# Re-timing of the hi/lo splits of x and of the stack copies around diagonal blocks, with late sync-queue work carried into the next block

A Trainium2 kernel in raw Bass, reviewed for correctness before it was run.

## The reference

~~~python
import numpy as np
import jax
import jax.numpy as jnp
def _softmax(x, axis=-1):
    return jax.nn.softmax(x, axis=axis)
def _gelu(x):
    return jax.nn.gelu(x, approximate=True)
def _silu(x):
    return jax.nn.silu(x)
def _sigmoid(x):
    return jax.nn.sigmoid(x)
def _layernorm(x, axis=-1, eps=1e-05):
    m = jnp.mean(x, axis=axis, keepdims=True)
    v = jnp.var(x, axis=axis, keepdims=True)
    return (x - m) / jnp.sqrt(v + eps)
def _scatter_add(tgt, idx, src, axis=0):
    return tgt.at[idx].add(src)
def _segment_sum(src, seg, n):
    return jax.ops.segment_sum(src, seg, n)
kernel_name = 'mk_rec_standalone_d1_rec_r8_e64205'
def setup_inputs(seed: int=0):
    np.random.seed(seed)
    _w = jnp.asarray
    def _rec_inputs():
        import jax
        import jax.numpy as jnp
        _rk = jax.random.key(seed)
        r_inputs = -0.000718957 + 1.00057 * jax.random.normal(jax.random.fold_in(_rk, 1), (2048, 40, 64), jnp.float32)
        return r_inputs
    r_inputs = _rec_inputs()
    def _L0_rec_setup():
        import jax, jax.numpy as jnp
        import numpy as np
        B, N, E = (1024, 40, 64)
        P = N * (N - 1) // 2
        def _pair_indices(n):
            row, col = ([], [])
            for i in range(n - 1):
                for j in range(i + 1, n):
                    row.append(i)
                    col.append(j)
            return (np.asarray(row), np.asarray(col))
        key = jax.random.key(seed)
        k1, k2 = jax.random.split(key)
        inputs = jax.random.normal(k1, (B, N, E), dtype=jnp.float32)
        std = float(np.sqrt(2.0 / (E + E)))
        param = jax.random.normal(k2, (E, P, E), dtype=jnp.float32) * std
        return {'inputs': inputs, 'param': param}
    _L0_rec_all = _L0_rec_setup()
    _L0_rec_in = {k: v for k, v in _L0_rec_all.items() if k in ('param',)}
    del _L0_rec_all
    return {'r_inputs': r_inputs, 'L0_rec_param': _L0_rec_in['param']}
def reference(r_inputs, L0_rec_param):
    import jax
    import jax.numpy as jnp
    def _L0_rec_ref(inputs, param):
        import jax, jax.numpy as jnp
        import numpy as np
        B, N, E = (1024, 40, 64)
        P = N * (N - 1) // 2
        def _pair_indices(n):
            row, col = ([], [])
            for i in range(n - 1):
                for j in range(i + 1, n):
                    row.append(i)
                    col.append(j)
            return (np.asarray(row), np.asarray(col))
        n = inputs.shape[1]
        rowidx, colidx = _pair_indices(n)
        p = inputs[:, rowidx]
        q = inputs[:, colidx]
        out = jnp.einsum('bie,fie,bif->bi', p, param, q)
        return out[:, None, :]
    y = _L0_rec_ref(r_inputs, L0_rec_param)
    return y
_drawn_inputs = setup_inputs
def setup_inputs(seed=0):
    import zlib
    import numpy as np
    out = dict(_drawn_inputs(seed))
    spreads = {}
    factors = {}
    for name, (base, spread) in spreads.items():
        noise = np.random.default_rng([zlib.crc32(name.encode()), seed]).standard_normal(out[name].shape)
        drawn = base * np.exp(spread * noise) if base else spread * noise
        out[name] = jnp.asarray(drawn.astype(out[name].dtype))
    for name, factor in factors.items():
        out[name] = (out[name] * factor).astype(out[name].dtype)
    return out
~~~

## The kernel before

This version passed the check below.

~~~python
from contextlib import ExitStack
import concourse.bass as bass
from concourse import mybir
from concourse.alu_op_type import AluOpType as ALU
F32 = mybir.dt.float32
F32R = mybir.dt.float32r
ACT = mybir.ActivationFunctionType
P = 128
BLK = 8
NJ = BLK // 2
BANK = 512
HALF = 1024
NC = HALF // BANK
LAST = [(2, 6), (3, 7)]
RECT = ([(j, d) for j in range(NJ) for d in range(2)]
        + [(j, d) for j in range(NJ) for d in range(2, BLK) if (j, d) not in LAST] + LAST)
DIAG = [(0, 1), (0, 2), (0, 3), (0, 4), (0, 5), (0, 6), (0, 7), (1, 4), (1, 3), (1, 6), (1, 5), (1, 7),
        (2, 5), (2, 7)] + LAST
def last_use(units, what, value):
    return max([s for s, u in enumerate(units) if u[what] == value], default=-1)
def build(nc, x, w, out):
    B, N, E = x.shape
    NPAIR = w.shape[1]
    assert E * 2 == P and N % BLK == 0 and B % HALF == 0 and NPAIR == N * (N - 1) // 2
    ROWS = N // BLK
    HALVES = B // HALF
    WJ = BLK * 2 * E
    ND = 3
    NG = -(-NPAIR // P)
    def pair(n, m):
        return n * (2 * N - n - 1) // 2 + m - n - 1
    UR, UD = len(RECT), len(DIAG)
    def row_of(half, mb):
        return half * ROWS + ROWS - 1 - mb
    def first_block(half, mb):
        return half * ROWS * (ROWS + 1) // 2 + sum(r + 1 for r in range(mb + 1, ROWS))
    def first_unit(half, mb):
        return sum(first_unit_rows(r) for _ in range(half) for r in range(ROWS)) + sum(
            first_unit_rows(r) for r in range(mb + 1, ROWS))
    def first_unit_rows(r):
        return r * UR + UD
    NK = first_block(HALVES, ROWS - 1)
    tasks, slot_tasks = [], {}
    def add_tasks(place, new):
        for i, t in new:
            slot_tasks.setdefault((place, i), []).append(len(tasks))
            tasks.append(t)
    def x_tasks(xb, half):
        return [("x", xb, half, c, j) for c in range(NC) for j in range(NJ)]
    low = {g: min(m // BLK for n in range(N) for m in range(n + 1, N) if pair(n, m) // P == g) for g in range(NG)}
    def done_groups(half, mb):
        return [(g, half) for g in sorted(low, reverse=True) if low[g] == mb]
    add_tasks("start", [(0, t) for t in x_tasks(ROWS - 1, 0) + x_tasks(ROWS - 2, 0)])
    for half in range(HALVES):
        new = [t for xb in (range(ROWS - 3, -1, -1) if half == 0 else [0]) for t in x_tasks(xb, half)]
        pace = min(1.0, len(new) / (UR - 3)) if half == 0 else 1.0
        add_tasks(("first", half), [(2 + int(i / pace), t) for i, t in enumerate(new)])
        done = done_groups(half - 1, 1) + done_groups(half - 1, 0) if half else []
        for at, (g, h) in zip((15, UR - 3), done):
            add_tasks(("first", half), [(at + c, ("out", g, h, c, 0)) for c in range(NC)])
        for mb in range(ROWS - 1, -1, -1):
            new = x_tasks(mb + 1, half + 1) if mb + 1 < ROWS and half + 1 < HALVES else []
            add_tasks(("diag", half, mb), [(i + 1, t) for i, t in enumerate(new)])
            if mb == ROWS - 1:
                groups = done[2:]
            elif mb > 0 or half == HALVES - 1:
                groups = done_groups(half, mb + 1)[:1]
            else:
                groups = []
            for at, (g, h) in zip((UD - 5,) if len(groups) < 2 else (2, UD - 3), groups):
                add_tasks(("diag", half, mb), [(at + c, ("out", g, h, c, 0)) for c in range(NC)])
    end_groups = done_groups(HALVES - 1, 1)[1:] + done_groups(HALVES - 1, 0)
    add_tasks("end", [(0, ("out", g, h, c, 0)) for g, h in end_groups for c in range(NC)])
    assert sorted(t[1:3] for t in tasks if t[0] == "out" and t[3]) == [(g, h) for g in range(NG) for h in range(HALVES)]
    task_no = {t: i for i, t in enumerate(tasks)}
    out_order = [(t[1], t[2]) for t in tasks if t[0] == "out" and t[3] == 0]
    x_order = [(t[1], t[2]) for t in tasks if t[0] == "x" and t[3:] == (0, 0)]
    def segments(g):
        runs = []
        for n in range(N):
            a, b = max(pair(n, n + 1), g * P), min(pair(n, n + 1) + N - 1 - n, (g + 1) * P)
            if a < b:
                runs.append((a - g * P, n, n + 1 + a - pair(n, n + 1), b - a))
        return runs
    def width(g):
        return min(P, NPAIR - g * P)
    with ExitStack() as ctx:
        def sb(name, shape, dt=F32):
            return ctx.enter_context(nc.sbuf_tensor(name, shape, dt))
        def sem(name):
            return ctx.enter_context(nc.semaphore(name))
        xT = sb("xT", [P, (N // 2) * HALF])
        stack = sb("stack", [P, BLK, HALF], F32R)
        w_raw = sb("w_raw", [P, 2, WJ])
        w_hi = sb("w_hi", [P, NJ, WJ], F32R)
        w_lo = sb("w_lo", [P, NJ, WJ], F32R)
        x_part = sb("x_part", [P, ND, HALF], F32R)
        x_nat = sb("x_nat", [P, NC, BANK // P, BLK * E])
        prod = sb("prod", [P, 4, HALF])
        o_blk = sb("o_blk", [P, BANK])
        o_pair = sb("o_pair", [P, HALF])
        o_nat = sb("o_nat", [P, HALF // P, P])
        ident = sb("ident", [P, P])
        pick = sb("pick", [P, 64])
        psT = ctx.enter_context(nc.psum_tensor("psT", [P, 3, NC * BANK], F32))
        psO = ctx.enter_context(nc.psum_tensor("psO", [P, BANK], F32))
        psX = ctx.enter_context(nc.psum_tensor("psX", [P, BANK], F32))
        N_START = len(slot_tasks["start", 0])
        def turn_bank(t):
            return psT[:, t % 6 // 2, t % 2 * BANK:(t % 2 + 1) * BANK] if t < N_START else psX[:, :]
        def turn_before(t):
            return t - 6 if t < N_START else t - 1 if t > N_START else -1
        scratch = nc.dram_tensor("scratch", [N, N, B], F32, kind="Internal").ap()
        const_zero = sem("const_zero")
        const_ready = sem("const_ready")
        x_nat_ready = [sem(f"x_nat_ready{c}") for c in range(NC)]
        turned = sem("turned")
        turn_out = sem("turn_out")
        x_hi_ready = sem("x_hi_ready")
        x_lo_ready = sem("x_lo_ready")
        stack_hi_ready = [sem(f"stack_hi_ready{dm}") for dm in range(BLK)]
        stack_lo_ready = [sem(f"stack_lo_ready{dm}") for dm in range(BLK)]
        w_raw_ready = [sem(f"w_raw_ready{i}") for i in range(2)]
        w_hi_ready = sem("w_hi_ready")
        w_ready = sem("w_ready")
        t_ready = sem("t_ready")
        prod_ready = sem("prod_ready")
        sums_ready = sem("sums_ready")
        sums_out = sem("sums_out")
        scratch_ready = sem("scratch_ready")
        o_pair_ready = [sem(f"o_pair_ready{i}") for i in range(3)]
        stored = sem("stored")
        def pair_slot(o):
            n = max(0, o - (len(out_order) - 3))
            return [o_pair[:, :], x_part[:, 0, :].bitcast(F32), x_part[:, 1, :].bitcast(F32)][n], o_pair_ready[n]
        def o_pair_loads(o):
            mine = range(o + 1) if o < len(out_order) - 2 else [o]
            return 16 * sum(len(segments(out_order[i][0])) for i in mine)
        NITEM = 2 * (BLK // 2)
        def part(row, item):
            return x_part[:, (NITEM * row + item) % ND, :]
        def wait_part_free(eng, row, item):
            r, i = divmod(NITEM * row + item - ND, NITEM)
            if r >= 0:
                for dm in (i // 2 * 2, i // 2 * 2 + 1):
                    eng.wait_ge((stack_lo_ready if i % 2 else stack_hi_ready)[dm], 16 * (r + 1))
                if i % 2 == 0:
                    eng.wait_ge(x_lo_ready, BLK // 2 * r + i // 2 + 1)
        def x_pair(half, mb, p):
            return xT[:, (NJ * mb + p) * HALF:(NJ * mb + p + 1) * HALF]
        block = ctx.enter_context(nc.Block())
        def rect_blocks(eng, half, mb):
            k, u, start = first_block(half, mb), first_unit(half, mb), 0
            if mb == ROWS - 1:
                yield k, u, mb - 1, True
                start = 1
            if mb - start == 1:
                yield k + start, u + start * UR, mb - 1 - start, False
            elif mb > start:
                with eng.Fori(start, mb) as i:
                    yield k + i, u + i * UR, i * -1 + (mb - 1), False
        rect_slots = [s % 3 for s in range(UR)]
        diag_slots = {True: [(s + 2) % 3 for s in range(UD)], False: [s % 3 for s in range(UD)]}
        def tail(slots):
            return {v: max(s for s in range(len(slots)) if slots[s] == v) - len(slots) for v in range(3)}
        either_tail = {v: max(tail(rect_slots)[v], tail(diag_slots[True])[v]) for v in range(3)}
        @block.tensor
        def _(pe):
            def turn(t):
                kind, a, half, c, j = tasks[t]
                if turn_before(t) >= 0:
                    pe.wait_ge(turn_out, turn_before(t) + 1)
                if kind == "x":
                    if j == 0:
                        pe.wait_ge(x_nat_ready[c], 16 * (x_order.index((a, half)) + 1))
                    for q in range(4):
                        mm = pe.transpose(turn_bank(t)[:, q * P:(q + 1) * P], x_nat[:, c, q, j * P:(j + 1) * P], ident[:, :])
                else:
                    o, n = out_order.index((a, half)), width(a)
                    if c == 0:
                        pe.wait_ge(pair_slot(o)[1], o_pair_loads(o))
                    for q in range(4):
                        b0 = c * BANK + q * P
                        mm = pe.transpose(turn_bank(t)[:, q * n:(q + 1) * n], pair_slot(o)[0][0:n, b0:b0 + P], ident[0:n, 0:n])
                mm.then_inc(turned, 1)
            def sum_group(units, first_pos, seen, last):
                for s in (first_pos, first_pos + 1):
                    j, dm = units[s]
                    for c in range(NC):
                        q = 2 * (dm % 2) + c
                        r = 8 * j + dm // 2
                        mm = pe.matmul(psO[32 * q:32 * q + 32, :], pick[:, 32 - r:64 - r],
                                       prod[:, s % 4, c * BANK:(c + 1) * BANK],
                                       start=q not in seen, stop=last and s == first_pos + 1 or last and dm % 2 == 0)
                        seen.add(q)
                if last:
                    mm.then_inc(sums_ready, 1)
            def one_block(units, k, u, slots, before, place, row, head):
                seen = set()
                for s, (j, dm) in enumerate(units):
                    if all(v[0] != j for v in units[:s]):
                        pe.wait_ge(w_ready, k * NJ + (j + 1))
                    if all(v[1] != dm for v in units[:s]):
                        pe.wait_ge(stack_hi_ready[dm], 16 * (row + 1))
                        pe.wait_ge(stack_lo_ready[dm], 16 * (row + 1))
                    last = max([v for v in range(s) if slots[v] == slots[s]], default=None)
                    if last is None and before is not None:
                        last = before[slots[s]]
                    if last is not None:
                        pe.wait_ge(prod_ready, u + (last + 1))
                    elif s < 3:
                        pe.wait_ge(turn_out, N_START)
                    for c in range(NC):
                        t = psT[:, slots[s], c * BANK:(c + 1) * BANK]
                        xs = stack[:, dm, c * BANK:(c + 1) * BANK]
                        pe.matmul(t, w_hi[:, j, dm * P:(dm + 1) * P], xs, start=True, stop=False)
                        mm = pe.matmul(t, w_lo[:, j, dm * P:(dm + 1) * P], xs, start=False, stop=True)
                    mm.then_inc(t_ready, 1)
                    if s % 2 == 1:
                        if s > 1:
                            pe.wait_ge(prod_ready, u + (s - 1))
                            if s == 3 and not head:
                                pe.wait_ge(sums_out, k)
                            sum_group(units, s - 3, seen, False)
                        elif not head:
                            pe.wait_ge(prod_ready, u)
                            sum_group(RECT, UR - 2, {0, 1, 2, 3}, True)
                    for t in slot_tasks.get((place, s), []):
                        turn(t)
            pe.wait_ge(const_ready, 4)
            for t in slot_tasks["start", 0]:
                turn(t)
            for half in range(HALVES):
                for mb in range(ROWS - 1, -1, -1):
                    row = row_of(half, mb)
                    for k, u, nb, peeled in rect_blocks(pe, half, mb):
                        head = peeled and half == 0
                        before = None if head else tail(diag_slots[False]) if peeled else either_tail
                        one_block(RECT, k, u, rect_slots, before, ("first", half) if peeled else None, row, head)
                    one_block(DIAG, first_block(half, mb) + mb, first_unit(half, mb) + mb * UR, diag_slots[mb > 0],
                              tail(rect_slots if mb > 0 else diag_slots[True]), ("diag", half, mb), row, False)
            pe.wait_ge(prod_ready, first_unit(HALVES, ROWS - 1))
            sum_group(RECT, UR - 2, {0, 1, 2, 3}, True)
            for t in slot_tasks["end", 0]:
                turn(t)
        @block.vector
        def _(dve):
            dve.memset(ident[:, :], 0.0).then_inc(const_zero, 1)
            dve.memset(pick[:, :], 0.0).then_inc(const_zero, 1)
            dve.wait_ge(const_zero, 2)
            dve.memset(pick[0:64, 32:33], 1.0).then_inc(const_ready, 1)
            dve.memset(pick[64:128, 36:37], 1.0).then_inc(const_ready, 1)
            def one_block(units, slots, u, nb):
                at = [(nb * NJ + j) * HALF for j in range(NJ)]
                if not isinstance(nb, int):
                    at = [dve.snap(a) for a in at]
                for s, (j, dm) in enumerate(units):
                    dve.wait_ge(t_ready, u + (s + 1))
                    dve.tensor_tensor(prod[:, s % 4, :], psT[:, slots[s], :],
                                      xT[:, bass.ds(at[j], HALF)], ALU.mult).then_inc(prod_ready, 1)
            for p in range(BLK // 2):
                dve.wait_ge(x_hi_ready, p + 1)
                wait_part_free(dve, 0, 2 * p + 1)
                dve.tensor_tensor(part(0, 2 * p + 1), x_pair(0, ROWS - 1, p), part(0, 2 * p).bitcast(F32),
                                  ALU.subtract).then_inc(x_lo_ready, 1)
            for half in range(HALVES):
                for mb in range(ROWS - 1, -1, -1):
                    for k, u, nb, peeled in rect_blocks(dve, half, mb):
                        xb = ROWS - 2 if peeled else 0
                        dve.wait_ge(turn_out, task_no["x", xb, half, NC - 1, NJ - 1] + 1)
                        one_block(RECT, rect_slots, u, nb)
                    one_block(DIAG, diag_slots[mb > 0], first_unit(half, mb) + mb * UR, mb)
        END = float("inf")
        HI_POS = [-0.5, -0.4, 7.0, 11.0]
        LO_POS = [-0.5, 3.5, 10.5, 15.0]
        HI_COPY = [0.6, 0.7, 2.6, 8.6, 8.9, 12.6, 14.6, 15.7]
        LO_COPY = [5.3, 5.3, 7.1, 8.8, 12.5, 12.8, 17.4, 17.4]
        def follow(units, place, diag, more):
            work = []
            if more:
                work += [(last_use(units, 0, j) + 0.6, "w", j) for j in range(NJ)]
                if diag:
                    work += [(HI_POS[p], "hi", p) for p in range(BLK // 2)]
                    work += [(LO_POS[p], "lo", p) for p in range(BLK // 2)]
            work += [(i + 0.8, "turn", t) for (p, i), ts in slot_tasks.items() if p == place and p for t in ts]
            work.append((1.7, "sums", 0))
            return sorted(work)
        def next_row(half, mb):
            return (half, mb - 1) if mb else (half + 1, ROWS - 1)
        @block.scalar
        def _(act):
            def split_w(k, u_free, j):
                act.wait_ge(w_raw_ready[j % 2], (k * 2 + (j // 2 + 1)) * 64)
                if u_free is not None:
                    act.wait_ge(t_ready, u_free)
                act.activation(w_hi[:, j, :].rearrange("p (m a e) -> p m a e", a=2, e=E),
                               w_raw[:, j % 2, :].rearrange("p (a m e) -> p m a e", a=2, e=E),
                               ACT.Copy).then_inc(w_hi_ready, 1)
            def split_x(half, mb, p):
                act.wait_ge(turn_out, task_no["x", mb, half, NC - 1, p] + 1)
                wait_part_free(act, row_of(half, mb), 2 * p)
                act.activation(part(row_of(half, mb), 2 * p), x_pair(half, mb, p), ACT.Copy).then_inc(x_hi_ready, 1)
            def take_turned(t):
                kind, a, half, c, j = tasks[t]
                if kind == "x":
                    if half > 0:
                        act.wait_ge(prod_ready, first_unit(half - 1, a) + first_unit_rows(a))
                    dst = xT[:, (a * NJ + j) * HALF + c * BANK:(a * NJ + j) * HALF + (c + 1) * BANK]
                    src = turn_bank(t)
                else:
                    o, n = out_order.index((a, half)), width(a)
                    if o > 0:
                        act.wait_ge(stored, 16 * o)
                    dst = o_nat[:, 4 * c:4 * c + 4, 0:n]
                    src = turn_bank(t)[:, 0:4 * n].rearrange("p (q n) -> p q n", n=n)
                act.wait_ge(turned, t + 1)
                act.activation(dst, src, ACT.Copy).then_inc(turn_out, 1)
            def take_sums(k):
                act.wait_ge(sums_ready, k + 1)
                act.wait_ge(scratch_ready, k * 64)
                act.activation(o_blk[:, :], psO[:, :], ACT.Copy).then_inc(sums_out, 1)
            def one_block(units, k, u, place, diag=None, head=False, more=True):
                for pos, what, i in follow(units, place, diag, more):
                    if what == "w":
                        split_w(k + 1, u + (last_use(units, 0, i) + 1), i)
                    elif what == "hi":
                        split_x(*next_row(*diag), i)
                    elif what == "turn":
                        take_turned(i)
                    elif what == "sums" and not head:
                        take_sums(k - 1)
            turns = slot_tasks["start", 0]
            for t in turns[:8]:
                take_turned(t)
            split_x(0, ROWS - 1, 0)
            split_w(0, None, 0)
            split_x(0, ROWS - 1, 1)
            split_w(0, None, 1)
            for t in turns[8:12]:
                take_turned(t)
            split_x(0, ROWS - 1, 2)
            split_w(0, None, 2)
            for t in turns[12:]:
                take_turned(t)
            split_w(0, None, 3)
            split_x(0, ROWS - 1, 3)
            for half in range(HALVES):
                for mb in range(ROWS - 1, -1, -1):
                    for k, u, nb, peeled in rect_blocks(act, half, mb):
                        one_block(RECT, k, u, ("first", half) if peeled else None, head=peeled and half == 0)
                    k = first_block(half, mb) + mb
                    one_block(DIAG, k, first_unit(half, mb) + mb * UR, ("diag", half, mb), (half, mb), more=k + 1 < NK)
            take_sums(NK - 1)
            for t in slot_tasks["end", 0]:
                take_turned(t)
        @block.gpsimd
        def _(pool):
            pool.wait_ge(const_zero, 2)
            pool.affine_select(out=ident[:, :], in_=ident[:, :], compare_op=ALU.not_equal, fill=1.0, base=0,
                               pattern=[[-1, P]], channel_multiplier=1).then_inc(const_ready, 2)
            def split_w(k, j):
                pool.wait_ge(w_hi_ready, k * NJ + (j + 1))
                pool.tensor_tensor(w_lo[:, j, :].rearrange("p (m a e) -> p m a e", a=2, e=E),
                                   w_raw[:, j % 2, :].rearrange("p (a m e) -> p m a e", a=2, e=E),
                                   w_hi[:, j, :].bitcast(F32).rearrange("p (m a e) -> p m a e", a=2, e=E),
                                   ALU.subtract).then_inc(w_ready, 1)
            def split_x(half, mb, p):
                row = row_of(half, mb)
                pool.wait_ge(x_hi_ready, BLK // 2 * row + p + 1)
                wait_part_free(pool, row, 2 * p + 1)
                pool.tensor_tensor(part(row, 2 * p + 1), x_pair(half, mb, p), part(row, 2 * p).bitcast(F32),
                                   ALU.subtract).then_inc(x_lo_ready, 1)
            for j in range(NJ):
                split_w(0, j)
            for half in range(HALVES):
                for mb in range(ROWS - 1, -1, -1):
                    for k, u, nb, peeled in rect_blocks(pool, half, mb):
                        for j in range(NJ):
                            split_w(k + 1, j)
                    k = first_block(half, mb) + mb
                    for pos, what, i in follow(DIAG, None, True, k + 1 < NK):
                        if what == "w":
                            split_w(k + 1, i)
                        elif what == "lo":
                            split_x(*next_row(half, mb), i)
        @block.sync
        def _(sp):
            blocks = [(half, mb, nb) for half in range(HALVES) for mb in range(ROWS - 1, -1, -1)
                      for nb in list(range(mb - 1, -1, -1)) + [mb]]
            def load_w(k, j):
                half, mb, nb = blocks[k]
                if 4 * k + j >= 2:
                    sp.wait_ge(w_ready, 4 * k + j - 1)
                d0 = 2 * j + 1 if nb == mb else 0
                for a in range(2):
                    i = pair(BLK * nb + 2 * j + a, BLK * mb + d0)
                    for r in range(2):
                        sp.dma_start(w_raw[64 * r:64 * r + 64, j % 2, (a * BLK + d0) * E:(a + 1) * BLK * E],
                                     w[:, i:i + BLK - d0, :].rearrange("f i e -> f (i e)")).then_inc(w_raw_ready[j % 2], 16)
            def load_x(xb, half, c):
                o = x_order.index((xb, half))
                if o > 0:
                    pxb, ph = x_order[o - 1]
                    sp.wait_ge(turned, task_no["x", pxb, ph, c, NJ - 1] + 1)
                b0 = half * HALF + c * BANK
                sp.dma_start(x_nat[:, c, :, :],
                             x[b0:b0 + BANK, BLK * xb:BLK * xb + BLK, :].rearrange("(t p) n e -> p t (n e)", p=P)
                             ).then_inc(x_nat_ready[c], 16)
            def copy_part(row, u_free, dm, lo):
                item = dm // 2 * 2 + lo
                sp.wait_ge(x_lo_ready if lo else x_hi_ready, BLK // 2 * row + dm // 2 + 1)
                if u_free is not None:
                    sp.wait_ge(t_ready, u_free)
                here = 64 * (dm % 2)
                to = 64 - here if lo else here
                sp.dma_start(stack[to:to + 64, dm, :].bitcast(F32), part(row, item)[here:here + 64, :].bitcast(F32)
                             ).then_inc((stack_lo_ready if lo else stack_hi_ready)[dm], 16)
            def write_sums(k):
                half, mb, nb = blocks[k]
                sp.wait_ge(sums_out, k + 1)
                for q in range(4):
                    a, c = q // 2, q % 2
                    b0 = half * HALF + c * BANK
                    dst = scratch[BLK * nb:BLK * nb + BLK, BLK * mb:BLK * mb + BLK, b0:b0 + BANK]
                    sp.dma_start(dst.rearrange("n (d a) b -> n d a b", a=2)[:, :, a, :],
                                 o_blk[32 * q:32 * q + 32, :]).then_inc(scratch_ready, 16)
            def load_pairs(o, k_last):
                g, half = out_order[o]
                sp.wait_ge(scratch_ready, 64 * (k_last + 1))
                if 1 <= o < len(out_order) - 2:
                    pg, ph = out_order[o - 1]
                    sp.wait_ge(turned, task_no["out", pg, ph, NC - 1, 0] + 1)
                for p0, n, m, cnt in segments(g):
                    sp.dma_start(pair_slot(o)[0][p0:p0 + cnt, :],
                                 scratch[n, m:m + cnt, half * HALF:(half + 1) * HALF]).then_inc(pair_slot(o)[1], 16)
            def store(o):
                g, half = out_order[o]
                sp.wait_ge(turn_out, task_no["out", g, half, NC - 1, 0] + 1)
                sp.dma_start(out[half * HALF:(half + 1) * HALF, 0, P * g:P * g + width(g)].rearrange("(t p) i -> p t i", p=P),
                             o_nat[:, :, 0:width(g)]).then_inc(stored, 16)
            load_x(ROWS - 1, 0, 0)
            load_x(ROWS - 1, 0, 1)
            load_w(0, 0)
            load_w(0, 1)
            load_x(ROWS - 2, 0, 0)
            for dm, lo in ((0, 0), (1, 0), (0, 1), (1, 1)):
                copy_part(0, None, dm, lo)
            load_x(ROWS - 2, 0, 1)
            load_w(0, 2)
            for dm, lo in ((2, 0), (3, 0), (2, 1), (3, 1)):
                copy_part(0, None, dm, lo)
            load_w(0, 3)
            for dm, lo in ((4, 0), (5, 0), (4, 1), (5, 1), (6, 0), (7, 0), (6, 1), (7, 1)):
                copy_part(0, None, dm, lo)
            spare = {k: [] for k in range(NK + 1)}
            for o, (g, h) in enumerate(out_order):
                p, i = next(at for at, ts in slot_tasks.items() if task_no["out", g, h, NC - 1, 0] in ts)
                if p == "end":
                    continue
                k = first_block(p[1], ROWS - 1) if p[0] == "first" else first_block(p[1], p[2]) + p[2]
                if p[0] == "diag" and p[2] > 0 and i > UD // 2 and (p[2] < ROWS - 1):
                    spare[k - 1].append((10.0, "pairs", o))
                elif p[0] == "diag" and p[2] > 0 and i < UD // 2:
                    spare[k - 1].append((10.0, "pairs", o))
                else:
                    spare[k].append((max(5.0, i - 11.1), "pairs", o))
                if k + 1 < NK and i > UR // 2:
                    spare[k + 1].append((7.0, "store", o))
                elif k + 1 < NK and p[0] == "diag" and i > UD // 2:
                    spare[k + 1].append((7.0, "store", o))
                else:
                    spare[k].append((i + 0.9, "store", o))
            for half in range(1, HALVES):
                for c in range(NC):
                    spare[first_block(half - 1, ROWS - 1) + 1].append((-1 + c, "x", (ROWS - 1, half, c)))
                    for mb in range(ROWS - 2, 1, -1):
                        spare[first_block(half - 1, mb - 1)].append((10 + 4 * c, "x", (mb, half, c)))
                    for mb in (1, 0):
                        spare[first_block(half - 1, mb) + mb].append((13 + 4.8 * c, "x", (mb, half, c)))
            for k, (half, mb, nb) in enumerate(blocks):
                diag, peeled = nb == mb, k == first_block(half, ROWS - 1)
                units = DIAG if diag else RECT
                place = ("diag", half, mb) if diag else ("first", half) if peeled else None
                row = row_of(half, mb)
                work = []
                if k + 1 < NK:
                    work += [(2.0, "w", 0), (4.2, "w", 1)]
                    work += [(last_use(units, 0, j) + 3.0, "w", j + 2) for j in range(2)]
                    if diag:
                        work += [(HI_COPY[dm], "copy", (dm, 0)) for dm in range(BLK)]
                        work += [(LO_COPY[dm], "copy", (dm, 1)) for dm in range(BLK)]
                if k > 0:
                    work.append((1.75, "sums", k - 1))
                work += spare[k]
                if k == 0:
                    for xb in range(ROWS - 3, -1, -1):
                        for c in range(NC):
                            before = task_no["x", xb + 1, 0, c, NJ - 1]
                            at = next((i for (p, i), ts in slot_tasks.items() if p == place and before in ts), -1)
                            work.append((at + 0.9 if at >= 0 else -4, "x", (xb, 0, c)))
                for pos, what, i in sorted(work, key=lambda v: v[0]):
                    if what == "w":
                        load_w(k + 1, i)
                    elif what == "copy":
                        u = first_unit(half, mb) + mb * UR
                        copy_part(row + 1, u + (last_use(DIAG, 1, i[0]) + 1), *i)
                    elif what == "sums":
                        write_sums(i)
                    elif what == "pairs":
                        load_pairs(i, k - 1)
                    elif what == "store":
                        store(i)
                    else:
                        load_x(*i)
            load_pairs(out_order.index(end_groups[0]), NK - 2)
            write_sums(NK - 1)
            for g, h in end_groups[1:]:
                load_pairs(out_order.index((g, h)), NK - 1)
            for g, h in end_groups:
                store(out_order.index((g, h)))
            sp.wait_ge(stored, 16 * len(out_order))
def kernel(r_inputs, L0_rec_param):
    import numpy as np
    import concourse.bacc as bacc
    from concourse.bass_utils import run_bass_kernel_spmd
    nc = bacc.Bacc("TRN2", target_bir_lowering=False, num_devices=1)
    x = np.ascontiguousarray(r_inputs)
    w = np.ascontiguousarray(L0_rec_param)
    x_ap = nc.dram_tensor("x", x.shape, F32, kind="ExternalInput").ap()
    w_ap = nc.dram_tensor("w", w.shape, F32, kind="ExternalInput").ap()
    out_ap = nc.dram_tensor("out", (x.shape[0], 1, w.shape[1]), F32, kind="ExternalOutput").ap()
    build(nc, x_ap, w_ap, out_ap)
    r = run_bass_kernel_spmd(nc, [{"x": x, "w": w}], core_ids=[0])
    return r.results[0]["out"]
~~~

## The change

The change moves the splits of the next row's x into high and low parts, and the copies that fill `stack`, to positions where their inputs should be ready, so that the ACT, Pool and sync queues stall less at the end of a diagonal block. Sync-queue work placed more than one unit past the end of a block is carried into the next block's list, with its position reduced by the block's length. Each copy now carries its own row, so a carried copy still waits for the correct `t_ready` count.

~~~diff
--- before.py
+++ after.py
@@ -270,12 +270,12 @@
                         dve.wait_ge(turn_out, task_no["x", xb, half, NC - 1, NJ - 1] + 1)
                         one_block(RECT, rect_slots, u, nb)
                     one_block(DIAG, diag_slots[mb > 0], first_unit(half, mb) + mb * UR, mb)
         END = float("inf")
-        HI_POS = [-0.5, -0.4, 7.0, 11.0]
-        LO_POS = [-0.5, 3.5, 10.5, 15.0]
+        HI_POS = [-0.5, -0.4, 8.0, 12.9]
+        LO_POS = [-0.5, 3.5, 12.5, 16.0]
         HI_COPY = [0.6, 0.7, 2.6, 8.6, 8.9, 12.6, 14.6, 15.7]
-        LO_COPY = [5.3, 5.3, 7.1, 8.8, 12.5, 12.8, 17.4, 17.4]
+        LO_COPY = [5.3, 5.3, 7.1, 8.8, 15.1, 15.1, 20.4, 20.4]
         def follow(units, place, diag, more):
             work = []
             if more:
                 work += [(last_use(units, 0, j) + 0.6, "w", j) for j in range(NJ)]
@@ -486,13 +486,17 @@
                 if k + 1 < NK:
                     work += [(2.0, "w", 0), (4.2, "w", 1)]
                     work += [(last_use(units, 0, j) + 3.0, "w", j + 2) for j in range(2)]
                     if diag:
-                        work += [(HI_COPY[dm], "copy", (dm, 0)) for dm in range(BLK)]
-                        work += [(LO_COPY[dm], "copy", (dm, 1)) for dm in range(BLK)]
+                        work += [(HI_COPY[dm], "copy", (row, dm, 0)) for dm in range(BLK)]
+                        work += [(LO_COPY[dm], "copy", (row, dm, 1)) for dm in range(BLK)]
                 if k > 0:
                     work.append((1.75, "sums", k - 1))
                 work += spare[k]
+                late = [(pos - len(units), what, i) for pos, what, i in work if pos >= len(units) + 1]
+                if k + 1 < NK:
+                    spare[k + 1] += late
+                    work = [v for v in work if v[0] < len(units) + 1]
                 if k == 0:
                     for xb in range(ROWS - 3, -1, -1):
                         for c in range(NC):
                             before = task_no["x", xb + 1, 0, c, NJ - 1]
@@ -501,10 +505,11 @@
                 for pos, what, i in sorted(work, key=lambda v: v[0]):
                     if what == "w":
                         load_w(k + 1, i)
                     elif what == "copy":
-                        u = first_unit(half, mb) + mb * UR
-                        copy_part(row + 1, u + (last_use(DIAG, 1, i[0]) + 1), *i)
+                        h, b = divmod(i[0], ROWS)
+                        u = first_unit(h, ROWS - 1 - b) + (ROWS - 1 - b) * UR
+                        copy_part(i[0] + 1, u + (last_use(DIAG, 1, i[1]) + 1), *i[1:])
                     elif what == "sums":
                         write_sums(i)
                     elif what == "pairs":
                         load_pairs(i, k - 1)
~~~

## The check

The check is the build for the chip, then a run in the instruction-level simulator with its race detector on. The run must end, and the outputs must be finite and agree with the reference within bounds. The ways it can end:

A. it passes
B. a data race: two accesses to the same memory (SBUF, PSUM or DRAM) that nothing orders, a PSUM bank conflict among them
C. a semaphore race: a wait that different increments can meet, or an increment or clear that is not ordered with a wait and can change what the wait sees
D. deadlock or hang: instructions wait on each other for ever, whether the build finds the cycle, the simulator stops, or the run times out
E. NaN or inf turns up in an output or on the way
F. wrong values: finite, but they differ from the reference by more than the check allows
G. a read of memory that was never written or still holds another tile's data, or an access out of bounds
H. the build refuses the kernel: no space, an operand or instruction that the hardware rules do not allow, or a check of the builder such as low-precision accumulation
I. the chip stops the program with an error

## The review, before the run

**What moves.** For a DIAG block `len(units)` is 16, so everything at 17 or later is carried over. That covers the low copies for dm 6 and 7 (20.4 becomes 4.4) and the second x load of `13 + 4.8 * c` (17.8 becomes 1.8). In RECT blocks the threshold is 33 and no position reaches it. The last block is excluded by `k + 1 < NK`.

**Carried copy arguments (safe).** `divmod(i[0], ROWS)` recovers half and row, and `u = first_unit(h, ROWS - 1 - b) + (ROWS - 1 - b) * UR` is the old diagonal `u`. The `t_ready` wait before overwriting `stack` keeps its value, and `copy_part(i[0] + 1, ...)` targets the correct row.

**stack (safe for races).** SP writes it after `t_ready` and PE reads it after `stack_hi_ready`/`stack_lo_ready` reach `16 * (row + 1)`. One copy per dm, part and row keeps the counts unambiguous.

**x_part (safe for races).** There are three slots, and `wait_part_free` makes item n wait for the copies of item n-3. A high item must also have been subtracted. All of this is explicit, so moving positions cannot create a race, but it can create a cycle.

**w path (safe).** Pool now runs w0, w1, lo2, w2, w3, lo3. The `load_w` waits count only `w_ready`, and w3 depends on `w_hi_ready` and not on lo3.

**Diagonal followed by a RECT block (mb = 4, 3, 2; safe).** The carried copies sit at 4.4, after sums (1.75) and the w loads (2.0, 4.2). Those need PE only through unit 1, and the splits for that block come from the previous block. PE first needs dm 6 at RECT unit 12. ACT has no "hi" work in a RECT block, so nothing before 4.4 depends on the carried copies.

**Diagonal followed by a diagonal (mb = 1 to mb = 0; least trust).** `rect_blocks` yields nothing for mb = 0, so in half 0 block 13 (diag mb 1) is followed directly by block 14 (diag mb 0). The low copies for row 4, dm 6 and 7, are carried into block 14.

SP order in block 14:
- 0.6 and 0.7: high copies of row 5 for dm 0 and 1
- 1.75: `write_sums(13)`
- 1.8: the carried x load
- 2.0: w
- 2.6: high copy of dm 2
- 4.2: w
- 4.4: carried low copies of row 4

ACT order in block 14: hi0 at -0.5, hi1 at -0.4, then `take_sums(13)` at 1.7.

hi1 is `split_x(1, 4, 1)`, which is row 5, item 2. `wait_part_free` computes divmod(40 + 2 - 3, 8) = (4, 7). ACT therefore waits for `stack_lo_ready[6]` and `[7]` to reach 80, the low copies of row 4. SP issues these only at 4.4.

SP stops earlier, at 1.75: `sp.wait_ge(sums_out, k + 1)` needs 14. `sums_out` is raised only by ACT's `take_sums(13)`, which comes after hi1 in ACT's in-order stream. ACT waits for SP and SP waits for ACT. PE then stops too, at s = 3 on `pe.wait_ge(sums_out, k)`.

Without the sums, the copy at 2.6 would close the same cycle. It needs `x_hi_ready` at 22, and hi1 is the 22nd increment.

Before the change, these copies stood at 17.4, inside block 13 and ahead of `write_sums(13)`, so hi1 could proceed. No other producer raises `stack_lo_ready[6]`, and no special case covers mb = 0.

**Earlier failures.** In blocks 0 to 13, xT reuse is guarded by `prod_ready`. hi3 at 12.9 now follows the out turns at 11.8 and 12.8, whose pair loads were issued in the previous block. lo2 and lo3 wait for high copies already queued. Nothing there races or stops. Shapes, operands and arithmetic are unchanged, so the build rules and numerics are not newly at risk.

Chances: A 4%, B 2%, C 1%, D 91%, E 0.3%, F 0.7%, G 0.5%, H 0.3%, I 0.2%.

Forecast: D

## The result

The version deadlocked.

~~~text
DeadlockException: Deadlock detected!
simulate(): machine quiescent with 25 timeline(s) still parked — deadlock:
  core 0 I-2555: parked on DeviceAcquire { device: Engine { engine: PE, component: WAIT_STAGE }, role: OTHER, parts: DeviceParts { mask: 65535, mode: 0 } }
  core 0 I-2555: parked on SemWait { wait: SyncWait { sync_type: semaphore, id: 105, ant_name: Some("turn_out"), wait_mode: sem_ge_imm, wait_value: Some(71), wait_reg: None }, receive_overhead_ns: 29 }
  core 0 I-2556: parked on DeviceAcquire { device: Engine { engine: PE, component: WAIT_STAGE }, role: OTHER, parts: DeviceParts { mask: 65535, mode: 0 } }
  core 0 I-2557: parked on DeviceAcquire { device: Engine { engine: PE, component: WAIT_STAGE }, role: OTHER, parts: DeviceParts { mask: 65535, mode: 0 } }
  core 0 I-2558: parked on DeviceAcquire { device: Engine { engine: PE, component: WAIT_STAGE }, role: OTHER, parts: DeviceParts { mask: 65535, mode: 0 } }
  core 0 I-2561: parked on DeviceAcquire { device: Engine { engine: PE, component: WAIT_STAGE }, role: OTHER, parts: DeviceParts { mask: 65535, mode: 0 } }
  core 0 I-5936: parked on SemWait { wait: SyncWait { sync_type: semaphore, id: 128, ant_name: Some("t_ready"), wait_mode: sem_ge_imm, wait_value: Some(388), wait_reg: None }, receive_overhead_ns: 7 }
  core 0 I-5938: parked on DeviceAcquire { device: Engine { engine: DVE, component: WAIT_STAGE }, role: OTHER, parts: DeviceParts { mask: 65535, mode: 0 } }
  core 0 I-5940: parked on DeviceAcquire { device: Engine { engine: DVE, component: WAIT_STAGE }, role: OTHER, parts: DeviceParts { mask: 65535, mode: 0 } }
  core 0 I-5942: parked on DeviceAcquire { device: Engine { engine: DVE, component: WAIT_STAGE }, role: OTHER, parts: DeviceParts { mask: 65535, mode: 0 } }
  core 0 I-5944: parked on DeviceAcquire { device: Engine { engine: DVE, component: WAIT_STAGE }, role: OTHER, parts: DeviceParts { mask: 65535, mode: 0 } }
  core 0 I-5946: parked on DeviceAcquire { device: Engine { engine: DVE, component: WAIT_STAGE }, role: OTHER, parts: DeviceParts { mask: 65535, mode: 0 } }
  core 0 I-5948: parked on DeviceAcquire { device: Engine { engine: DVE, component: WAIT_STAGE }, role: OTHER, parts: DeviceParts { mask: 65535, mode: 0 } }
  core 0 I-5950: parked on DeviceAcquire { device: Engine { engine: DVE, component: WAIT_STAGE }, role: OTHER, parts: DeviceParts { mask: 65535, mode: 0 } }
  core 0 I-5952: parked on DeviceAcquire { device: Engine { engine: DVE, component: WAIT_STAGE }, role: OTHER, parts: DeviceParts { mask: 65535, mode: 0 } }
[cut]
~~~

## The repair

A later version passed the same check. Against the failing version:

~~~diff
--- before.py
+++ after.py
@@ -493,7 +493,7 @@
                     work.append((1.75, "sums", k - 1))
                 work += spare[k]
                 late = [(pos - len(units), what, i) for pos, what, i in work if pos >= len(units) + 1]
-                if k + 1 < NK:
+                if k + 1 < NK and not (diag and mb == 1):
                     spare[k + 1] += late
                     work = [v for v in work if v[0] < len(units) + 1]
                 if k == 0:
~~~

## Why

**The lines.** Two edits together cause the stop. `LO_COPY` now ends in `20.4, 20.4`, and `late = [(pos - len(units), what, i) for pos, what, i in work if pos >= len(units) + 1]` moves such entries into `spare[k + 1]`. A DIAG block has 16 units, so the low copies of dm 6 and 7 land at 4.4 in the next block's sync list.

**Where it bites.** For mb = 0, `rect_blocks` yields nothing, so in half 0 the diagonal of mb = 1 (block 13) is followed directly by the diagonal of mb = 0 (block 14). The row-4 low copies of dm 6 and 7 are issued in block 14.

**Code order in block 14.**
- SP: high copies of row 5 at 0.6 and 0.7, `write_sums(13)` at 1.75, the high copy of dm 2 at 2.6, then the carried low copies at 4.4.
- ACT: `split_x` p = 0 at -0.5, p = 1 at -0.4, `take_sums(13)` at 1.7, `take_turned(70)` at 1.8.

**Who waits for whom.** ACT's p = 1 split writes row 5, item 2. `wait_part_free` computes divmod(40 + 2 - 3, 8) = (4, 7), so it waits for `stack_lo_ready[6]` and `[7]` to reach 80. Only the carried SP copies supply that. SP stands before them in `write_sums(13)`, which needs `sums_out` at 14. Only `take_sums(13)` supplies that, and it stands behind the split on ACT. Each holds what the other needs.

**The message.** The tasks before block 14's own number 16 + 24 + 3 × (8 + 2) = 70, so that block's turns begin at 70. PE runs task 70 after unit 1 and task 71 after unit 2. `turn_before(71)` is 70, so task 71 waits for `turn_out` at 71, which is ACT taking task 70 out. That work is behind the stuck split, and this is the printed PE wait of 71.

DVE's printed wait is `t_ready` at 388. Block 14 starts at unit 384, so 388 is its fourth unit (s = 3). PE has issued units 0 to 2 and stopped in the turn that follows unit 2.

**The repair.** `and not (diag and mb == 1)` keeps late work in the block of an mb = 1 diagonal. The copies then run at the end of block 13, before `write_sums(13)`. There they wait on Pool's lo3 of block 13 and on `t_ready` at 383 and 384, both units of block 13. The back edge is gone, so this is a cure.

The condition also covers half 1, block 28 into block 29. Block 29 is the last and has no "hi" work on ACT, so this cycle could not close there; excluding it was not needed for this fault (not run).

**What has nothing to do with it.** The repair leaves the new `HI_POS`, `LO_POS`, `LO_COPY` and the `divmod` row recovery as they were, and that version passed. Carrying into a RECT block also remains.

With the old 17.4, the same carry would put the copies at 1.4, ahead of 1.75, and this cycle would not close (not run).

**Not settled.** The printed message is cut, and no ACT or SP line is in it. Their exact positions come from the code; the PE and DVE lines agree with them.

## On a chip

It would hang on a chip as well: ACT and SP each wait for a semaphore value that only a later instruction of the other supplies. This rests on the code's in-order queues and on the Trainium skill's "Debugging Trainium Hangs", which lists an unsatisfiable set of semaphore waits as a cause of hangs; no chip run is shown.

## The review in hindsight

The review named the right letter and the right cycle. The deciding step was to list SP and ACT in block 14 side by side, and to work out divmod(40 + 2 - 3, 8) = (4, 7), which ties ACT's second split to copies that SP now issues after `write_sums(13)`. The repair excludes exactly the mb = 1 diagonal that the review marked least trusted.

One detail was wrong: "PE then stops too, at s = 3 on `pe.wait_ge(sums_out, k)`." The run shows PE parked on `turn_out` at 71, one step earlier, in the turn placed after unit 2. The review did not follow the `slot_tasks` of ("diag", 0, 0). They start at task 70, and ACT takes that task out at 1.8, behind the same stuck split. Counting tasks up to 70 would have given the wait that the tool printed. The forecast does not depend on it.

The review placed the copies at 4.4, behind the sums at 1.75, but did not say that the old 17.4, carried by the same rule, would have landed at 1.4, before the sums (not run).

## What to carry to other kernels

When work in an in-order queue is moved later, list everything it now falls behind and ask whether any of those waits needs, directly or through another engine, the moved work itself. Do this for each kind of neighbouring block, above all where a loop is empty and two blocks that are usually apart become adjacent. Keeping every wait's value correct does not help if the producer is issued behind a wait on its own consumer.
